# A change to a kernel

A Trainium2 kernel in Tile. Each change is traced through the code before it is run; then its result is given, and at the end why.

## The kernel

This version passes the check below. Parts that the changes do not touch are left out, as marked.

~~~python
import math
from contextlib import ExitStack
import concourse.bass as bass
import concourse.tile as tile
from concourse import mybir
from concourse.masks import make_identity
from concourse._compat import with_exitstack
F32 = mybir.dt.float32
AF = mybir.ActivationFunctionType
ALU = mybir.AluOpType
AX = mybir.AxisListType
PSUM = bass.MemoryType.PSUM
DRAM = bass.MemoryType.DRAM
P = 128
NEG = -1e30
BIG = 3.0e38
def bcast(ap, axis, n):
    ap = ap.unsqueeze(axis)
    shape = list(ap.shape)
    shape[axis] = n
    return ap.broadcast_to(shape)
@with_exitstack
def general_kernel(
# ... lines 24 to 36 left out
    wbT: bass.AP,
# ... lines 38 to 43 left out
    w_outT: bass.AP,
    b_out: bass.AP,
    out: bass.AP,
):
    nc = tc.nc
    S, I, C = x.shape
    CZ = z.shape[2]
    H = wbT.shape[1]
    D0 = C // H
    H1, D1, BAND = 4, 64, 16
    G = 32
    GE = C // G
    NB = I // P
    KC = C // P
# ... lines 58 to 62 left out
    const = ctx.enter_context(tc.tile_pool(name="const", bufs=1))
# ... lines 64 to 66 left out
    ones = const.tile([P, P], F32, name="ones")
    nc.vector.memset(ones, 1.0)
# ... lines 69 to 80 left out
    def load_row(src, name):
        n = src.shape[0]
        t = const.tile([P, n], F32, name=name)
        nc.sync.dma_start(t, src.unsqueeze(0).broadcast_to([P, n]))
# ... lines 85 to 107 left out
    def gn_finish(st, nj, pool, psum, tag):
# ... lines 109 to 113 left out
        ps = psum.tile([P, 512], F32, name=f"gps_{tag}", tag="mm")
# ... lines 115 to 121 left out
        ps2 = psum.tile([P, 512], F32, name=f"gps2_{tag}", tag="mm")
# ... lines 123 to 128 left out
        for dst, src in ((M, mu), (R, rs)):
# ... lines 130 to 137 left out
    GA = min(16, S)
# ... lines 139 to 145 left out
    w_out = load_chunks(w_outT, C, "w_out")
    wb = const.tile([CZ, H], F32, name="wb")
    nc.sync.dma_start(wb, wbT)
# ... lines 149 to 156 left out
    bout_r = load_row(b_out, "bout_r")
# ... lines 158 to 163 left out
    with tc.tile_pool(name="pre", bufs=2) as pre, tc.tile_pool(
        name="pre1", bufs=1
    ) as pre1, tc.tile_pool(name="pre_ps", bufs=2, space=PSUM) as pps:
        lnb_w = pre1.tile([P, KC, P], F32, name="lnb_w")
        for k in range(KC):
            nc.vector.tensor_scalar_mul(lnb_w[:, k, :], ones, lnb_c[:, k : k + 1])
        for w, dst in ((wq, qb), (wk, kb)):
            for m in range(KC):
                ps = pps.tile([P, 512], F32, name="b_ps", tag="mm")
# ... lines 173 to 179 left out
        ps = pps.tile([P, 512], F32, name="b_ps", tag="mm")
# ... lines 181 to 184 left out
        nc.vector.tensor_scalar_mul(lzb_w, ones, lzb_c)
        ps = pps.tile([P, 512], F32, name="b_ps", tag="mm")
        nc.tensor.matmul(ps[:, :H], lzb_w, wb, start=True, stop=True)
# ... lines 188 to 193 left out
        nc.vector.tensor_scalar_mul(wb, wb, lzw_c)
# ... lines 195 to 197 left out
        nga = S // GA
        st0 = pre1.tile([P, G, nga, 6], F32, name="st0")
        JB = 32
        zjobs = [(b, j) for b in range(NB) for j in range(0, I, JB)]
        def z_front(b, j0):
            zt = pre.tile([P, JB, CZ], F32, name="zt", tag="zt", bufs=3)
            nc.sync.dma_start(zt, z[b * P : (b + 1) * P, j0 : j0 + JB, :])
            st = pre.tile([P, JB, 6], F32, name="zst", tag="zst")
            for j in range(JB):
                nc.vector.bn_stats(st[:, j, :], zt[:, j, :])
            mu = pre.tile([P, JB], F32, name="zmu", tag="zmu")
            df = pre.tile([P, JB], F32, name="zdf", tag="zdf")
            var = pre.tile([P, JB], F32, name="zvar", tag="zvar")
            nc.vector.tensor_add(mu, st[:, :, 1], st[:, :, 4])
            nc.vector.tensor_scalar_mul(mu, mu, 0.5)
            nc.vector.tensor_sub(df, st[:, :, 1], st[:, :, 4])
            nc.vector.scalar_tensor_tensor(df, df, 0.25, df, ALU.mult, ALU.mult)
            nc.vector.tensor_add(var, st[:, :, 2], st[:, :, 5])
            nc.vector.scalar_tensor_tensor(var, var, 1.0 / CZ, df, ALU.mult, ALU.add)
            nc.vector.tensor_scalar_add(var, var, 1e-5)
            nc.gpsimd.tensor_tensor(zt, zt, bcast(mu, 2, CZ), ALU.subtract)
            rs = pre.tile([P, JB], F32, name="zrs", tag="zrs")
            nt = pre.tile([P, JB], F32, name="znt", tag="znt")
            nc.scalar.activation(rs, var, AF.Sqrt)
            nc.vector.reciprocal(rs, rs)
            nc.vector.tensor_mul(nt, rs, rs)
            nc.vector.tensor_mul(nt, nt, var)
            nc.vector.tensor_scalar(nt, nt, -0.5, 1.5, ALU.mult, ALU.add)
            nc.vector.tensor_mul(rs, rs, nt)
            return zt, rs
        def z_back(b, j0, zt, rs):
            ps_b = pps.tile([P, JB, H], F32, name="ps_b", tag="bias")
            def project(q, zT):
                for a in range(4):
                    nc.tensor.matmul(ps_b[:, q * 4 + a, :], zT[:, a, :], wb, start=True, stop=True)
            last = None
            for q in range(JB // 4):
                ps_t = pps.tile([P, 512], F32, name="ps_t", tag="zT", bufs=3)
                for a in range(4):
                    nc.tensor.transpose(ps_t[:, a * P : (a + 1) * P], zt[:, q * 4 + a, :], ident)
# ... lines 238 to 248 left out
        per = -(-len(zjobs) // nga)
        behind = None
        for j in range(nga):
# ... lines 252 to 254 left out
            for job in zjobs[j * per : (j + 1) * per]:
                front = z_front(*job)
                if behind is not None:
                    z_back(*behind)
                behind = (*job, *front)
        z_back(*behind)
        M0, R0 = gn_finish(st0, nga, pre1, pps, "l0")
# ... lines 262 to 270 left out
    ) as ps_s, tc.tile_pool(name="ps_t", bufs=2, space=PSUM) as ps_t, tc.tile_pool(
        name="ps_o", bufs=1, space=PSUM
    ) as ps_o:
        def mm(name):
            return ps_mm.tile([P, 512], F32, name=name, tag="mm")
        def prep(p, d):
# ... lines 277 to 280 left out
            nc.sync.dma_start(mj, mask[s0 : s0 + 2, :].unsqueeze(0).broadcast_to([P, 2, I]))
# ... lines 282 to 285 left out
            yield
# ... lines 287 to 295 left out
            yield
# ... lines 297 to 301 left out
            yield
            xgT = sb.tile([P, KC, N2], F32, name="xgT", tag="xgT", bufs=1)
            xnT = sb.tile([P, KC, N2], F32, name="xnT", tag="xnT")
            for dst, src in ((xgT, xg), (xnT, xn)):
                for k in range(KC):
                    ps = mm("ps_x")
# ... lines 308 to 310 left out
                    yield
# ... lines 312 to 314 left out
            for w, src, dst, kind in ((wq, xnT, qT, 0), (wk, xnT, kT, 1), (wg, xgT, gT, 2)):
                for m in range(KC):
                    ps = mm("ps_p")
# ... lines 318 to 327 left out
                    yield
            v = sb.tile([P, 2, NB, C], F32, name="v", tag="v")
            for r in range(2):
                ps = mm("ps_v")
# ... lines 332 to 341 left out
                yield
# ... lines 343 to 350 left out
            yield
# ... lines 352 to 359 left out
        def scores(d, r, hs, row):
# ... lines 361 to 363 left out
            for b in range(NB):
                for h in hs:
                    c, q = divmod(h, P // D0)
                    rs = slice(q * D0, (q + 1) * D0)
# ... lines 368 to 410 left out
        def finish_row(d, r, row, xo):
# ... lines 412 to 416 left out
            ps = mm("ps_r")
# ... lines 418 to 430 left out
            ps = mm("ps_y")
# ... lines 432 to 441 left out
        for _ in prep(0, d):
            pass
        xo = None
        for p in range(NP):
# ... lines 446 to 450 left out
            def drain1():
                r_, h_, e_ = pend1.pop(0)
                pend2.append((r_, h_, values(h_, e_)))
            def drain2():
                r_, h_, eT_ = pend2.pop(0)
# ... lines 456 to 463 left out
            for r, h in work:
                if h == 0:
                    rws.append(
# ... lines 467 to 476 left out
                next(ahead, None)
# ... lines 478 to 485 left out
            for _ in ahead:
# ... lines 487 to 513 left out
    ) as ps_s, tc.tile_pool(name="ps1_t", bufs=2, space=PSUM) as ps_t, tc.tile_pool(
        name="ps1_o", bufs=1, space=PSUM
    ) as ps_o:
        def mm1(name):
            return ps_mm.tile([P, 512], F32, name=name, tag="mm")
        def prep1(p, d):
# ... lines 520 to 524 left out
            nc.gpsimd.tensor_tensor(xt, xt, bcast(bout_r, 1, 2 * NB), ALU.add)
            d["xb"] = xt
            yield
            xgT = sb.tile([P, KC, N2], F32, name="xgT1", tag="xgT")
            for k in range(KC):
                ps = mm1("ps_x1")
# ... lines 531 to 533 left out
                yield
            qT = sb.tile([P, KC, N2], F32, name="qT1", tag="qT")
            kT = sb.tile([P, KC, N2], F32, name="kT1", tag="kT")
            for n, dst in ((0, qT), (1, kT)):
                for m in range(KC):
                    ps = mm1("ps_p1")
# ... lines 540 to 547 left out
                    yield
            v = sb.tile([P, 2, NB, C], F32, name="v1", tag="v")
            vm = sb.tile([KM, 2, C], F32, name="vm1", tag="vm")
            for r in range(2):
                ps = mm1("ps_v1")
# ... lines 553 to 562 left out
                yield
            ps = mm1("ps_vm")
# ... lines 565 to 574 left out
            yield
        def scores1(d, r, c):
# ... lines 577 to 583 left out
            pss = [ps_s.tile([P, 512], F32, name="ps_sc1", tag="s") for _ in range(2)]
            for q0, nq, k0, nk, at in wins:
                for q in range(2):
                    rs = slice(q * D1, (q + 1) * D1)
# ... lines 588 to 635 left out
        def apply1(d, r, c, o, eT, emT):
            for q in range(2):
                hs = slice((2 * c + q) * D1, (2 * c + q + 1) * D1)
# ... lines 639 to 643 left out
        def finish1(d, r, o, yo):
            oT = sb.tile([P, KC, I], F32, name="oT1", tag="oT")
            nc.vector.tensor_copy(oT, o)
            ps = mm1("ps_y1")
            for b in range(NB):
                for k in range(KC):
                    nc.tensor.matmul(
                        ps[:, b * C : (b + 1) * C], oT[:, k, b * P : (b + 1) * P], w_out[:, k, :],
# ... lines 652 to 658 left out
        for _ in prep1(0, d):
            pass
        for p in range(NP):
# ... lines 662 to 665 left out
            def step1():
                r_, c_, e_ = pend1.pop(0)
                pend2.append((r_, c_, values1(*e_)))
            def step2():
                r_, c_, eT_ = pend2.pop(0)
# ... lines 671 to 675 left out
            for r in range(2):
                for c in range(KC):
                    pend1.append((r, c, scores1(d, r, c)))
                    for _ in range(3):
                        next(ahead, None)
# ... lines 681 to 688 left out
            for _ in ahead:
                pass
            nc.sync.dma_start(rows(out, 2 * p, 2), yo)
            d = nxt
@with_exitstack
def fast_kernel(
    ctx: ExitStack,
    tc: tile.TileContext,
    x: bass.AP,
    z: bass.AP,
    mask: bass.AP,
    maskT: bass.AP,
    ln_m_w: bass.AP,
    ln_m_b: bass.AP,
    ln_z_w: bass.AP,
    ln_z_b: bass.AP,
    wqT: bass.AP,
    wkT: bass.AP,
    wvT: bass.AP,
    wbT: bass.AP,
    wgT: bass.AP,
    bg: bass.AP,
    woT: bass.AP,
    bo: bass.AP,
    w_inT: bass.AP,
    b_in: bass.AP,
    w_outT: bass.AP,
    b_out: bass.AP,
    out: bass.AP,
    verdict: bass.AP,
):
    nc = tc.nc
    S, I, C = x.shape
    CZ = z.shape[2]
    H = wbT.shape[1]
    D0 = C // H
    H1, D1, BAND = 4, 64, 16
    G = 32
    GE = C // G
    NB = I // P
    KC = C // P
    NP = S // 2
    N2 = 2 * I
    assert (I, C, CZ, H, D0, NB, KC) == (256, 256, 128, 8, 32, 2, 2)
    QS = 1.0 / math.sqrt(D0)
    QS1 = 1.0 / math.sqrt(D1)
    const = ctx.enter_context(tc.tile_pool(name="const", bufs=1))
    dram = ctx.enter_context(tc.tile_pool(name="dram", bufs=1, space=DRAM))
    ident = const.tile([P, P], F32, name="ident")
    make_identity(nc, ident)
    ones = const.tile([P, P], F32, name="ones")
    nc.vector.memset(ones, 1.0)
    avg = const.tile([P, P], F32, name="avg")
# ... lines 742 to 759 stand in the diff
            nc.vector.bn_stats(st[:, g, j, :], src_tile[:, :, g * GE : (g + 1) * GE])
    def gn_merge(src_tile, n, run, j, pool):
        if j == 0:
            gn_stats(src_tile, n, run, 0)
            return
        st = pool.tile([P, G, 1, 6], F32, name="gst", tag="gst", bufs=2)
        d = pool.tile([P, G, 2], F32, name="gd", tag="gd", bufs=2)
        d2 = pool.tile([P, G, 2], F32, name="gd2", tag="gd2", bufs=2)
        gn_stats(src_tile, n, st, 0)
        new = st.rearrange("p g a (h f) -> p g (a h) f", f=3)
        old = run.rearrange("p g a (h f) -> p g (a h) f", f=3)
        each = n * GE / 2
        nc.vector.tensor_sub(d, new[:, :, :, 1], old[:, :, :, 1])
        nc.vector.scalar_tensor_tensor(d2, d, each * j / (j + 1), d, ALU.mult, ALU.mult)
        nc.vector.tensor_add(d2, d2, new[:, :, :, 2])
        nc.vector.tensor_add(old[:, :, :, 2], old[:, :, :, 2], d2)
        nc.vector.scalar_tensor_tensor(
            old[:, :, :, 1], d, 1.0 / (j + 1), old[:, :, :, 1], ALU.mult, ALU.add
        )
        nc.vector.tensor_add(old[:, :, :, 0], old[:, :, :, 0], new[:, :, :, 0])
    def gn_finish(st, nj, pool, psum, tag):
        mv = pool.tile([P, G, 2], F32, name=f"mv_{tag}", tag="gn_mv")
        for g in range(G):
            nc.vector.bn_aggr(mv[:, g, :], st[:, g, :, :].rearrange("p a b -> p (a b)"))
        mean_p = pool.tile([P, G], F32, name=f"mean_{tag}", tag="gn_a")
        nc.vector.tensor_copy(mean_p, mv[:, :, 0])
        ps = psum.tile([P, 512], F32, name=f"gps_{tag}", tag="mm")
        nc.tensor.matmul(ps[:, :G], avg, mean_p, start=True, stop=True)
        mu = pool.tile([P, G], F32, name=f"mu_{tag}", tag="gn_b")
        nc.vector.tensor_copy(mu, ps[:, :G])
        d = pool.tile([P, G], F32, name=f"d_{tag}", tag="gn_c")
        nc.vector.tensor_sub(d, mean_p, mu)
        nc.vector.tensor_mul(d, d, d)
        nc.vector.tensor_add(d, d, mv[:, :, 1])
        ps2 = psum.tile([P, 512], F32, name=f"gps2_{tag}", tag="mm")
        nc.tensor.matmul(ps2[:, :G], avg, d, start=True, stop=True)
        rs = pool.tile([P, G], F32, name=f"rs_{tag}", tag="gn_d")
        nc.vector.tensor_scalar_add(rs, ps2[:, :G], 1e-5)
        nc.gpsimd.tensor_tensor(rs, rs, mhalf[:, :G], ALU.pow)
        M = const.tile([P, C], F32, name=f"M_{tag}")
        R = const.tile([P, C], F32, name=f"R_{tag}")
        for dst, src in ((M, mu), (R, rs)):
            nc.vector.tensor_copy(dst.rearrange("p (g e) -> p g e", e=GE), bcast(src, 2, GE))
        return M, R
    def gn_apply(dst, src, M, R):
        n = src.shape[1]
        nc.gpsimd.tensor_tensor(dst, src, bcast(M, 1, n), ALU.subtract)
        nc.gpsimd.tensor_tensor(dst, dst, bcast(R, 1, n), ALU.mult)
    def rows(ap, s0, n):
        return ap[s0 : s0 + n].rearrange("s (b p) c -> p (s b) c", p=P)
    GA = min(16, S)
    eb = const.tile([P, H, NB, I], F32, name="eb")
    lnb_c = load_col(ln_m_b, "lnb_c")
    wq = load_chunks(wqT, C, "wq")
# ... lines 814 to 820 stand in the diff
    wg = load_chunks(wgT, C, "wg")
    wo = load_chunks(woT, C, "wo")
    w_in = load_chunks(w_inT, 3 * C, "w_in")
    w_out = const.tile([P, KC, C], F32, name="w_out")
# ... lines 825 to 841 stand in the diff
    vb_r = const.tile([P, C], F32, name="vb_r")
    bz_r = const.tile([P, H], F32, name="bz_r")
    ok = const.tile([P, 32], F32, name="ok")
    done = []
    def check(src, lo, hi, pool):
        n = src.shape[1]
        a = pool.tile([P, 512], F32, name="chk", tag="chk", bufs=1)[:, :n]
        nc.vector.tensor_scalar(a, src, lo, None, ALU.is_gt)
        nc.vector.scalar_tensor_tensor(a, src, hi, a, ALU.is_lt, ALU.mult)
        nc.vector.tensor_reduce(ok[:, len(done) : len(done) + 1], a, AX.X, ALU.min)
        done.append(src)
    def group_pairs(src, g):
        return src[:, :, g * GE : (g + 2) * GE].rearrange("p n (h e) -> p n e h", h=2)
    def moments_steps(run, n, pool, psum, tag):
        ps = psum.tile([P, 512], F32, name=f"gps_{tag}", tag="mm")
        mean_p = pool.tile([P, G], F32, name=f"mean_{tag}", tag="gn_a", bufs=1)
        nc.vector.tensor_copy(mean_p, run[:, :, 1])
        nc.tensor.matmul(ps[:, :G], avg, mean_p, start=True, stop=True)
        yield
        mu = pool.tile([P, G], F32, name=f"mu_{tag}", tag="gn_b", bufs=1)
        nc.vector.tensor_copy(mu, ps[:, :G])
        d = pool.tile([P, G], F32, name=f"d_{tag}", tag="gn_c", bufs=1)
        nc.vector.tensor_sub(d, mean_p, mu)
        nc.vector.tensor_mul(d, d, d)
        nc.vector.scalar_tensor_tensor(d, run[:, :, 2], 1.0 / n, d, ALU.mult, ALU.add)
        ps2 = psum.tile([P, 512], F32, name=f"gps2_{tag}", tag="mm")
        nc.tensor.matmul(ps2[:, :G], avg, d, start=True, stop=True)
        yield
        rs = pool.tile([P, G], F32, name=f"rs_{tag}", tag="gn_d", bufs=1)
        nc.vector.tensor_scalar_add(rs, ps2[:, :G], 1e-5)
        nc.gpsimd.tensor_tensor(rs, rs, mhalf[:, :G], ALU.pow)
        yield
        M = const.tile([P, C], F32, name=f"M_{tag}")
        R = const.tile([P, C], F32, name=f"R_{tag}")
        for dst, src in ((M, mu), (R, rs)):
            nc.vector.tensor_copy(dst.rearrange("p (g e) -> p g e", e=GE), bcast(src, 2, GE))
        yield M, R
    pz = tc.alloc_tile_pool(name="pre_z", bufs=1, side="right")
    px = tc.alloc_tile_pool(name="pre_x", bufs=1, side="left")
    ps_mm = tc.alloc_tile_pool(name="ps_mm", bufs=2, space=PSUM)
    pps = tc.alloc_tile_pool(name="pre_ps", bufs=2, space=PSUM)
    def mm(name):
        return ps_mm.tile([P, 512], F32, name=name, tag="mm")
    def weights():
        lnb_w = pz.tile([P, KC, P], F32, name="lnb_w")
        for k in range(KC):
            nc.vector.tensor_scalar_mul(lnb_w[:, k, :], ones, lnb_c[:, k : k + 1])
        for w, dst in ((wq, qb), (wk, kb)):
            pss = []
            for m in range(KC):
                ps = mm("b_ps")
                for k in range(KC):
                    nc.tensor.matmul(
                        ps[:, 0:1], w[:, k, m * P : (m + 1) * P], lnb_c[:, k : k + 1],
                        start=(k == 0), stop=(k == KC - 1),
                    )
                pss.append(ps)
            yield
            for m in range(KC):
                nc.vector.tensor_copy(dst[:, m : m + 1], pss[m][:, 0:1])
        nc.vector.tensor_scalar_mul(qb, qb, QS)
        ps_v = mm("b_ps")
        for k in range(KC):
            nc.tensor.matmul(ps_v[:, :C], lnb_w[:, k, :], wv[:, k, :], start=(k == 0), stop=(k == KC - 1))
        lzb_w = pz.tile([P, P], F32, name="lzb_w")
        nc.vector.tensor_scalar_mul(lzb_w, ones, lzb_c)
        ps_z = mm("b_ps")
        nc.tensor.matmul(ps_z[:, :H], lzb_w, wb, start=True, stop=True)
        yield
        nc.vector.tensor_copy(vb_r, ps_v[:, :C])
        nc.vector.tensor_copy(bz_r, ps_z[:, :H])
        for k in range(KC):
            nc.vector.tensor_scalar(wq[:, k, :], wq[:, k, :], lnw_c[:, k : k + 1], QS, ALU.mult, ALU.mult)
            nc.vector.tensor_scalar_mul(wk[:, k, :], wk[:, k, :], lnw_c[:, k : k + 1])
            nc.vector.tensor_scalar_mul(wv[:, k, :], wv[:, k, :], lnw_c[:, k : k + 1])
        nc.vector.tensor_scalar_mul(wb, wb, lzw_c)
        for ws in ((wq, wk), (wv,)):
            pss = []
            for w in ws:
                ps = mm("b_ps")
                for k in range(KC):
                    nc.tensor.matmul(ps[:, :C], avg, w[:, k, :], start=(k == 0), stop=(k == KC - 1))
                pss.append(ps)
            if ws == (wv,):
                ps_b = mm("b_ps")
                nc.tensor.matmul(ps_b[:, :H], avg, wb, start=True, stop=True)
            yield
            for w, ps in zip(ws, pss):
                for k in range(KC):
                    nc.vector.scalar_tensor_tensor(w[:, k, :], ps[:, :C], -1.0 / KC, w[:, k, :], ALU.mult, ALU.add)
        nc.vector.tensor_sub(wb, wb, ps_b[:, :H])
        nc.vector.memset(wbz, 0.0)
        for j in range(4):
            nc.vector.tensor_copy(wbz[:, j, j, :], wb)
        yield
        for k in range(KC):
            nc.vector.tensor_scalar_mul(w_in[:, k, 0:C], w_in[:, k, 0:C], QS1)
        nc.vector.tensor_scalar_mul(bin_c[:, 0:KC], bin_c[:, 0:KC], QS1)
        nc.vector.tensor_scalar_mul(bg_c, bg_c, 0.5)
        nc.vector.tensor_scalar_mul(wo.rearrange("p k n -> p (k n)"), wo.rearrange("p k n -> p (k n)"), 0.5)
    nga = S // GA
    st0 = pz.tile([P, nga, G, 3], F32, name="st0")
    IB, IS = 32, 64
# ... lines 945 to 960 stand in the diff
                mark(i // (IB // 4))
            nc.vector.bn_stats(
                st[:, i : i + 2, :].rearrange("p i f -> p (i f)"),
                zt[:, i : i + 2, :].rearrange("p i c -> p c i"),
            )
        at = i0 % IS
        if at == 0:
            zrs = pz.tile([P, IS], F32, name="zrs", tag="zrs", bufs=3)
        rs = zrs[:, at : at + IB]
        nc.vector.tensor_scalar(rs, st[:, :, 2], 1.0 / CZ, 1e-5, ALU.mult, ALU.add)
        nc.gpsimd.tensor_tensor(rs, rs, mhalf[:, :IB], ALU.pow)
        return zt, zrs
    def z_back(b, i0, zt, rs):
        nonlocal turned
        at = i0 % IS
        for j in range(at // 16, (at + IB) // 16):
            zTs = []
            for g in range(4):
                ps_t = pps.tile([P, 512], F32, name="ps_t", tag="zT", bufs=3)
                i = (4 * j + g) * 4 - at
                for a in range(4):
                    nc.tensor.transpose(ps_t[:, a * P : (a + 1) * P], zt[:, i + a, :], ident)
                zT = pz.tile([P, 512], F32, name="zT", tag="zT", bufs=10)
                nc.scalar.copy(zT, ps_t)
                zTs.append(zT)
            z_project()
            turned = (b, i0 - at, rs, j, zTs)
    def z_project():
        nonlocal turned, ps_b
        if turned is None:
            return
        (b, i0, rs, j, zTs), turned = turned, None
        if j == 0:
            ps_b = pps.tile([P, 512], F32, name="ps_b", tag="bias", bufs=1)
        for g in range(4):
            nc.tensor.matmul(
                ps_b[32 * g : 32 * (g + 1), :], wbz[:, j].rearrange("p a h -> p (a h)"), zTs[g],
                start=(j == 0), stop=(j == 3),
            )
        if j == 1:
            z_exp()
        if j < 3:
            return
        bT = pz.tile([P, 512], F32, name="bT", tag="bT", bufs=2)
        nc.scalar.copy(bT, ps_b)
        ps_k = pps.tile([P, 4, 4, 4, H], F32, name="ps_k", tag="keys", bufs=1)
        for a in range(4):
            nc.tensor.transpose(
                ps_k[:, a].rearrange("p g j h -> p (g j h)"), bT[:, a * P : (a + 1) * P], ident
            )
        bt = pz.tile([P, IS, H], F32, name="bt", tag="bt", bufs=2)
        for j in range(4):
            q = slice(j * 16, (j + 1) * 16)
            nc.vector.tensor_tensor(
                bt[:, q, :].rearrange("p (g a) h -> p g a h", g=4), ps_k[:, :, :, j, :].rearrange("p a g h -> p g a h"),
                bcast(rs[:, q].rearrange("p (g a) -> p g a", g=4), 3, H), ALU.mult,
            )
        weighed.append((b, i0, bt))
    def z_exp():
        while weighed:
            b, i0, bt = weighed.pop()
            for h in range(H):
                nc.scalar.activation(
                    eb[:, h, :, b * P + i0 // NB : b * P + (i0 + IS) // NB],
                    bt[:, :, h].rearrange("p (u b) -> p b u", b=NB), AF.Exp, bias=bz_r[:, h : h + 1],
                )
    def x_block(j):
# ... lines 1028 to 1035 stand in the diff
        run = pz.tile([P, G, 3], F32, name="run0")
        d = pz.tile([P, nga, G], F32, name="run0_d")
        nc.vector.tensor_reduce(run[:, :, 1], st0[:, :, :, 1].rearrange("p j g -> p g j"), AX.X, ALU.add)
        nc.vector.tensor_scalar_mul(run[:, :, 1], run[:, :, 1], 1.0 / nga)
        nc.vector.tensor_tensor(d, st0[:, :, :, 1], bcast(run[:, :, 1], 1, nga), ALU.subtract)
        nc.vector.scalar_tensor_tensor(d, d, float(each), d, ALU.mult, ALU.mult)
        nc.vector.tensor_tensor(d, d, st0[:, :, :, 2], ALU.add)
        nc.vector.tensor_reduce(run[:, :, 2], d.rearrange("p j g -> p g j"), AX.X, ALU.add)
        return moments_steps(run, nga * each, pz, ps_mm, "l0")
    GB = min(8, S)
    HQ = P // D0
    NT = 2 * NB
    x1 = [dram.tile([GB, I, C], F32, name=f"x1_{j}") for j in range(S // GB)]
    rs_d = [dram.tile([NT * P], F32, name=f"rs_d{p}") for p in range(NP)]
    rsum = dram.tile([NP, HQ, 2, KC, I], F32, name="rsum")
    st1 = const.tile([P, G, 3], F32, name="st1")
    RC = 2 * KC
    pick = const.tile([P, RC, RC, D0 // RC], F32, name="pick")
    nc.vector.memset(pick, 0.0)
    for n in range(RC):
        nc.vector.memset(pick[:, n, n, :], 1.0)
    class Pair:
        def __init__(self, p):
            self.p = p
            self.oT = {}
            self.xt = la.tile([P, NT, C], F32, name="xt", tag="xt", bufs=5)
            nc.sync.dma_start(
                self.xt.rearrange("p (s b) c -> p s (b c)", b=NB),
                x[2 * p : 2 * p + 2].rearrange("s (p b) c -> p s (b c)", b=NB),
            )
        def centre(self):
            self.xg = la.tile([P, NT, C], F32, name="xg", tag="xg", bufs=2)
            nc.gpsimd.tensor_tensor(self.xg, self.xt, bcast(M0, 1, NT), ALU.subtract)
        def scale(self):
            nc.gpsimd.tensor_tensor(self.xg, self.xg, bcast(R0, 1, NT), ALU.mult)
        def residual(self):
            nc.gpsimd.tensor_tensor(self.xt, self.xt, bcast(bo_r, 1, NT), ALU.add)
        def moments(self, r):
            if r == 0:
                self.st = la.tile([P, NT, 6], F32, name="lst", tag="lst", bufs=2)
                self.mv = la.tile([P, NT, 2], F32, name="lmv", tag="lmv", bufs=2)
            for t in range(r * NB, (r + 1) * NB):
                nc.vector.bn_stats(self.st[:, t, :], self.xg[:, t, :])
            if r == 0:
                return
            for t in range(NT):
                nc.vector.bn_aggr(self.mv[:, t, :], self.st[:, t, :])
            self.rs = la.tile([P, NT], F32, name="lrs", tag="lrs", bufs=2)
            nc.vector.tensor_scalar_add(self.rs, self.mv[:, :, 1], 1e-5)
        def root(self):
            nc.gpsimd.tensor_tensor(self.rs, self.rs, mhalf[:, :NT], ALU.pow)
        def send(self, queue=nc.sync):
            queue.dma_start(rs_d[self.p].rearrange("(t p) -> p t", p=P), self.rs)
        def fetch(self, queue=nc.sync):
            self.rs_r = la.tile([P, NT * P], F32, name="rs_r", tag="rs_r", bufs=2)
            queue.dma_start(self.rs_r, rs_d[self.p].unsqueeze(0).broadcast_to([P, NT * P]))
# ... lines 1092 to 1107 left out
        def project(self, which, m):
# ... lines 1109 to 1116 left out
            ps = mm("ps_p")
# ... lines 1118 to 1125 left out
        def values(self, r):
            if r == 0:
                self.v = la.tile([P, 2, NB, C], F32, name="v", tag="v", bufs=2)
            self.ps_v = mm("ps_v")
# ... lines 1130 to 1141 left out
        def scores(self, r, c):
            self.pss = [ps_s.tile([P, 2, NB, I], F32, name="ps_sc", tag="s") for _ in range(2)]
            for b in range(NB):
                for q in range(HQ):
                    rs = slice(q * D0, (q + 1) * D0)
# ... lines 1147 to 1155 left out
        def add_bias(self, r, c, pss):
            es = []
            for a in range(2):
# ... lines 1159 to 1161 left out
                es.append(e)
            eb2 = []
            for a in range(2):
                t = lb.tile([P, 2, I], F32, name="eboth", tag=f"eboth{a}", bufs=2)
                nc.gpsimd.tensor_tensor(t, es[a][:, :, 0, :], es[a][:, :, 1, :], ALU.add)
                eb2.append(t)
# ... lines 1168 to 1189 left out
        def invert(self):
# ... lines 1191 to 1196 left out
            for q in range(HQ):
                nc.sync.dma_start(
                    self.rvb[q * D0 : (q + 1) * D0].rearrange("p r c i -> p (r c i)"),
                    rsum[self.p, q].rearrange("r c i -> (r c i)").unsqueeze(0).broadcast_to([D0, RC * I]),
# ... lines 1201 to 1203 left out
        def out_row(self, r):
            nonlocal xo
# ... lines 1206 to 1208 left out
            self.ps_y = mm("ps_y")
# ... lines 1210 to 1229 left out
    def moments_of(src, j):
        new = st1 if j == 0 else lb.tile([P, G, 3], F32, name="gst", tag="gst", bufs=2)
        for g in range(0, G, 2):
            later.append(lambda g=g: nc.vector.bn_stats(
# ... lines 1234 to 1240 left out
            nc.vector.tensor_sub(d, new[:, :, 1], st1[:, :, 1])
            nc.vector.scalar_tensor_tensor(d2, d, each * j / (j + 1), d, ALU.mult, ALU.mult)
            nc.vector.tensor_add(d2, d2, new[:, :, 2])
            nc.vector.tensor_add(st1[:, :, 2], st1[:, :, 2], d2)
            nc.vector.scalar_tensor_tensor(
                st1[:, :, 1], d, 1.0 / (j + 1), st1[:, :, 1], ALU.mult, ALU.add
            )
        later.append(merge)
    def some(n):
        for _ in range(min(n, len(later))):
            later.pop(0)()
    def nothing(*_):
        pass
    class Nobody:
        def __getattr__(self, name):
            return nothing
    def pair(p):
        return Pair(p) if p < NP else Nobody()
    turned, weighed = None, []
    zrs = ps_b = la = lb = ps_s = ps_o = M0 = R0 = None
    now = nxt = nn = None
    steps = None
    def begin():
        nonlocal steps
        steps = x_moments()
        next(steps)
    def take():
        nonlocal la, now
        px.release()
        la = tc.alloc_tile_pool(name="l0_early", bufs=1, side="left", reuse_waits="tile")
        now = pair(0)
    def norm():
        nonlocal M0, R0, nxt
        M0, R0 = next(steps)
        now.centre()
        now.scale()
        nxt = pair(1)
    def weigh():
        nonlocal nn
        now.moments(0)
        now.moments(1)
        now.root()
        nn = pair(2)
    plan = {
        (0, 4): begin, (1, 1): lambda: next(steps), (1, 3): lambda: next(steps), (1, 4): take, (2, 3): norm,
        (3, 4): weigh,
        (5, 3): lambda: now.send(nc.scalar),
        (6, 4): lambda: now.turn([mm("ps_x") for _ in range(KC)]),
        (7, 2): lambda: now.fetch(nc.scalar),
        (7, 4): lambda: now.normal(),
# ... lines 1291 to 1309 stand in the diff
                    ended = n
            mark(4)
        assert not plan
        z_back(*behind)
        z_project()
        z_exp()
        now.project("qT", 0)
        now.project("kT", 0)
        for f in ("centre", "scale"):
            getattr(nxt, f)()
        for r in range(2):
            nxt.moments(r)
    pps.release()
    pz.release()
    lb = tc.alloc_tile_pool(name="l0_late", bufs=1, side="right", reuse_waits="tile")
    ps_s = tc.alloc_tile_pool(name="ps_s", bufs=2, space=PSUM, reuse_waits="tile")
    ps_o = tc.alloc_tile_pool(name="ps_o", bufs=1, space=PSUM, reuse_waits="tile")
    ov = ps_o.tile([P, I], F32, name="ps_ov")
    su = ps_o.tile([P, I], F32, name="ps_su")
    with tc.manual_schedule():
        old = was = Nobody()
        es = nn3 = None
        for p in range(NP):
            nxt.root()
            nxt.send()
            ps = now.scores(0, 0)
            e = now.add_bias(0, 0, ps)
            was.apply(1, 1, es)
            was.gate(1, 1)
            was.invert()
            nxt.fetch()
            nn.centre()
            if p == 0:
                nxt.residual()
            now.project("qT", 1)
            now.project("kT", 1)
            some(1)
            now.values(0)
            now.keep_values(0)
            es = e
            ps = now.scores(0, 1)
            e = now.add_bias(0, 1, ps)
            nn.scale()
            if p == 0:
                now.residual()
            now.apply(0, 0, es)
            now.project("gT", 0)
            now.gate(0, 0)
            old.out_row(1)
            some(1)
# ... lines 1360 to 1373 left out
            es = e
            ps = now.scores(1, 1)
            e = now.add_bias(1, 1, ps)
            was.normalize(1)
            nn.residual()
            now.apply(1, 0, es)
            now.gate(1, 0)
            nxt.project("qT", 0)
            nxt.project("kT", 0)
            nn.moments(1)
            some(3)
            was.out_row(0)
            was.keep_row(0)
            es = e
            old, was, now, nxt, nn = was, now, nxt, nn, nn3
        was.apply(1, 1, es)
        was.gate(1, 1)
        was.invert()
        old.out_row(1)
        old.keep_row(1)
        for r in range(2):
            was.normalize(r)
            was.out_row(r)
            was.keep_row(r)
        some(len(later))
    *_, (M1, R1) = moments_steps(st1, S * NB * GE, lb, ps_mm, "l1")
    for pool in (lb, la, ps_o, ps_s, ps_mm):
        pool.release()
    KB, NK = 64, I // 64
    W = KB + 2 * BAND
    def q0(k):
        return min(max(k * KB - BAND, 0), I - W)
    def half(k):
        return slice((k % 2) * KB, (k % 2 + 1) * KB)
    bw = const.tile([P, NK // 2, W], F32, name="bw")
    nc.gpsimd.memset(bw, 1.0)
    for k in range(NK):
        off = q0(k) - k * KB
        for sign in (1, -1):
            nc.gpsimd.affine_select(
                out=bw[half(k), k // 2, :], in_=bw[half(k), k // 2, :], compare_op=ALU.is_ge, fill=0.0,
                base=BAND + sign * off, pattern=[[sign, W]], channel_multiplier=-sign,
            )
    DH = P // H1
    LATE = 8
    rsum1 = dram.tile([NP, H1, 2, I], F32, name="rsum1")
    with tc.tile_pool(name="l1", bufs=2) as sb, tc.tile_pool(
        name="l1s", bufs=4
    ) as sm, tc.tile_pool(name="ps1_mm", bufs=2, space=PSUM) as ps_mm, tc.tile_pool(
        name="ps1_s", bufs=1, space=PSUM
    ) as ps_s, tc.tile_pool(name="ps1_o", bufs=1, space=PSUM) as ps_o:
        def mm1(name):
            return ps_mm.tile([P, 512], F32, name=name, tag="mm")
        bv_w = const.tile([P, KC, P], F32, name="bv_w")
        for k in range(KC):
            nc.vector.tensor_scalar_mul(bv_w[:, k, :], ones, bv_c[:, k : k + 1])
        ps = mm1("ps_bo")
        for k in range(KC):
            nc.tensor.matmul(ps[:, :C], bv_w[:, k, :], w_out[:, k, :], start=(k == 0), stop=(k == KC - 1))
        nc.vector.tensor_add(bout_r, bout_r, ps[:, :C])
        nM1 = const.tile([P, KC], F32, name="nM1")
        R1c = const.tile([P, KC], F32, name="R1c")
        for k in range(KC):
            ps = mm1("ps_mr")
            for n, src in enumerate((M1, R1)):
                nc.tensor.transpose(ps[:, n * P : (n + 1) * P], src[:, k * P : (k + 1) * P], ident)
            nc.vector.tensor_scalar_mul(nM1[:, k : k + 1], ps[:, 0:1], -1.0)
            nc.vector.tensor_copy(R1c[:, k : k + 1], ps[:, P : P + 1])
            nc.vector.tensor_scalar_mul(w_in[:, k, :], w_in[:, k, :], R1c[:, k : k + 1])
        o_eo = [ps_o.tile([P, 2, I], F32, name=f"ps_o1_{n}", tag=f"o{n}") for n in range(2)]
        su_eo = [ps_o.tile([P, I], F32, name=f"ps_su1_{n}", tag=f"su{n}") for n in range(2)]
        for n in range(2):
            nc.vector.memset(o_eo[n], 0.0)
            nc.vector.memset(su_eo[n], 0.0)
        class Pair1:
            def __init__(self, p):
                self.p = p
                s0 = 2 * p
                self.xt = sb.tile([P, 2 * NB, C], F32, name="xt1", tag="xt", bufs=4)
                nc.sync.dma_start(self.xt, rows(x1[s0 // GB], s0 % GB, 2))
                self.es, self.oT = {}, {}
            def turn(self, k):
                if k == 0:
                    self.xgT = sb.tile([P, KC, N2], F32, name="xgT1", tag="xgT")
                ps = mm1("ps_x1")
                for t in range(2 * NB):
                    nc.tensor.transpose(ps[:, t * P : (t + 1) * P], self.xt[:, t, k * P : (k + 1) * P], ident)
                nc.scalar.activation(self.xgT[:, k, :], ps, AF.Identity, bias=nM1[:, k : k + 1])
                if k == KC - 1:
                    nc.gpsimd.tensor_tensor(self.xt, self.xt, bcast(bout_r, 1, 2 * NB), ALU.add)
            def project(self, which, m):
                n = ("qT", "kT").index(which)
                if m == 0:
                    setattr(self, which, sb.tile([P, KC, N2], F32, name=f"{which}1", tag=which))
                ps = mm1("ps_p1")
                for k in range(KC):
                    nc.tensor.matmul(
                        ps, w_in[:, k, n * C + m * P : n * C + (m + 1) * P], self.xgT[:, k, :],
                        start=(k == 0), stop=(k == KC - 1),
                    )
                nc.scalar.activation(
                    getattr(self, which)[:, m, :], ps, AF.Identity, bias=bin_c[:, n * KC + m : n * KC + m + 1]
                )
            def values(self, r):
                if r == 0:
                    self.v = sb.tile([P, 2, NB, C], F32, name="v1", tag="v")
                ps = mm1("ps_v1")
                for b in range(NB):
                    t = r * NB + b
                    for k in range(KC):
                        nc.tensor.matmul(
                            ps[:, b * C : (b + 1) * C], self.xgT[:, k, t * P : (t + 1) * P], w_in[:, k, 2 * C : 3 * C],
                            start=(k == 0), stop=(k == KC - 1),
                        )
                nc.scalar.copy(self.v[:, r, :, :].rearrange("p b c -> p (b c)"), ps)
            def scores(self, r):
                ps = ps_s.tile([P, 2, 512], F32, name="ps_sc1", tag="s")
                at = lambda q, c, j: ps[:, q, (c * 2 + j) * W : (c * 2 + j + 1) * W]
                for c in range(KC):
                    for k in range(NK):
                        for q in range(2):
                            rs = slice(q * D1, (q + 1) * D1)
# ... lines 1496 to 1509 left out
            def apply(self, r):
                e = self.es[r]
                for a in range(3):
                    for j in range(NK // 2):
                        for h in range(H1):
                            for k in (2 * j, 2 * j + 1):
                                at = slice(h * DH, (h + 1) * DH)
                                n = k % 2
                                to = o_eo[n][at, a, q0(k) : q0(k) + W] if a < 2 else su_eo[n][at, q0(k) : q0(k) + W]
                                w = (self.v[half(k), r, j, h * D1 + a * DH : h * D1 + (a + 1) * DH] if a < 2
                                     else ones[half(k), :DH])
# ... lines 1521 to 1542 left out
            def out_row(self, r):
                if r == 0:
                    self.yo = sb.tile([P, 2 * NB, C], F32, name="yo", tag="yo")
                ps = mm1("ps_y1")
                for b in range(NB):
                    for k in range(KC):
                        nc.tensor.matmul(
                            ps[:, b * C : (b + 1) * C], self.oT[r][:, k, b * P : (b + 1) * P], w_out[:, k, :],
# ... lines 1551 to 1564 left out
        def check_all(src, lo, hi):
            for i in range(0, src.shape[1], 512):
                n = min(512, src.shape[1] - i)
                checks.append(lambda i=i, n=n: check(src[:, i : i + n], lo, hi, sm))
# ... lines 1569 to 1587 left out
        with tc.manual_schedule():
            was = Nobody()
            for p in range(NP - 1):
# ... lines 1591 to 1610 left out
                if checks and p > 0:
                    checks.pop(0)()
# ... lines 1613 to 1630 left out
        ps = mm1("ok_ps")
        nc.tensor.matmul(ps[:, 0:1], ones, tot, start=True, stop=True)
# ... lines 1633 to 1642 left out
def kernel(**inputs):
# ... lines 1644 to 1654 left out
    first = lambda a: a[0]
    x_shape = tuple(inputs["x"].shape)
    given = [
        ("x", laid("x", first)),
        ("z", laid("L0_conv_z", first)),
        ("mask", laid("L0_conv_msa_mask", first)),
# ... lines 1661 to 1668 left out
        ("wbT", laid("L0_conv_Wb", t)),
# ... lines 1670 to 1675 left out
        ("w_outT", laid("L1_conv_w_out", t)),
# ... lines 1677 to 1680 left out
    for name, a in given:
        arrays[f"in_{name}_dram"] = a
        args.append(
            nc.dram_tensor(f"in_{name}_dram", a.shape, _mybir.dt.from_np(a.dtype), kind="ExternalInput").ap()
        )
    args.append(nc.dram_tensor("out_0_dram", x_shape[1:], _mybir.dt.float32, kind="ExternalOutput").ap())
# ... lines 1687 to 1690 left out
~~~

## The check

Each version is built for the chip and then run in the instruction-level simulator with its race detector on. The run must end, and the outputs must be finite and agree with the reference within bounds. A version can fail by a data race, a semaphore race, a deadlock, NaN or inf, wrong values, a read of memory that it has not written, or a refusal by the build. The simulator fills memory that was never written with NaN and refuses most reads of bytes that still belong to an earlier tile. Tile gives a tile its slot at its first write; tiles of one tag take their slots in the order in which the code first writes them, while other ready work may be reordered; a deadlock over slots is found when the kernel is built. The race detector takes semaphore waits and drains, with what follows from them, as order. Queue order serves between TensorE's matmuls and transposes, except in the row-tile case below; on another engine it does not order a compute instruction's write after an earlier compute instruction's read, whatever the distance. It also counts as data races, when nothing orders them, two engines on one PSUM bank and 32-partition quadrant, reads included; two matmuls from different row tiles of one tiling mode into one bank and quadrant; and two Pool instructions in which different Q7 cores both read or both write the same 16 partitions, the cores being counted from each operand's start partition. A wait on an engine's compute instruction covers its earlier compute instructions. Most reads of SBUF or PSUM bytes last written under another tensor's name are refused, padding included.

## Change 1, to the kernel above

~~~diff
--- before.py
+++ after.py
@@ -742,18 +742,22 @@
     nc.vector.memset(avg, 1.0 / P)
     mhalf = const.tile([P, 64], F32, name="mhalf")
     nc.vector.memset(mhalf, -0.5)
+    queued = []
+    def load(n):
+        for _ in range(min(n, len(queued))):
+            nc.scalar.dma_start(*queued.pop(0))
     def load_chunks(src, n, name):
         t = const.tile([P, src.shape[0] // P, n], F32, name=name)
-        nc.scalar.dma_start(t, src.rearrange("(k p) n -> p k n", p=P))
+        queued.append((t, src.rearrange("(k p) n -> p k n", p=P)))
         return t
     def load_col(src, name):
         t = const.tile([P, src.shape[0] // P], F32, name=name)
-        nc.scalar.dma_start(t, src.rearrange("(k p) -> p k", p=P))
+        queued.append((t, src.rearrange("(k p) -> p k", p=P)))
         return t
     def load_row(src, name):
         n = src.shape[0]
         t = const.tile([P, n], F32, name=name)
-        nc.scalar.dma_start(t, src.unsqueeze(0).broadcast_to([P, n]))
+        queued.append((t, src.unsqueeze(0).broadcast_to([P, n])))
         return t
     def gn_stats(src_tile, n, st, j):
         for g in range(G):
@@ -814,7 +818,7 @@
     wk = load_chunks(wkT, C, "wk")
     wv = load_chunks(wvT, C, "wv")
     wb = const.tile([CZ, H], F32, name="wb")
-    nc.scalar.dma_start(wb, wbT)
+    queued.append((wb, wbT))
     lnw_c = load_col(ln_m_w, "lnw_c")
     lzw_c = load_col(ln_z_w, "lzw_c")
     lzb_c = load_col(ln_z_b, "lzb_c")
@@ -825,17 +829,17 @@
     for a in range(KC):
         for h in range(H1):
             n = P // H1
-            nc.scalar.dma_start(w_out[h * n : (h + 1) * n, a, :], w_outT[(2 * h + a) * n : (2 * h + a + 1) * n, :])
+            queued.append((w_out[h * n : (h + 1) * n, a, :], w_outT[(2 * h + a) * n : (2 * h + a + 1) * n, :]))
     bg_c = load_col(bg, "bg_c")
     bin_c = load_col(b_in[0 : 2 * C], "bin_c")
     bo_r = load_row(bo, "bo_r")
     bv_c = const.tile([P, KC], F32, name="bv_c")
     for h in range(H1):
         n = P // H1
-        nc.scalar.dma_start(
+        queued.append((
             bv_c[h * n : (h + 1) * n, :],
             b_in[2 * C + h * D1 : 2 * C + (h + 1) * D1].rearrange("(a i) -> i a", i=n),
-        )
+        ))
     bout_r = load_row(b_out, "bout_r")
     qb = const.tile([P, KC], F32, name="qb")
     kb = const.tile([P, KC], F32, name="kb")
@@ -945,16 +949,17 @@
     zjobs = [(b, i) for b in range(NB) for i in range(0, I, IB)]
     z_rows = z.rearrange("(u t) (p b) c -> t p u (b c)", t=NB, b=NB)
     wbz = pz.tile([P, 4, 4, H], F32, name="wbz")
-    def z_front(b, i0, first):
-        nonlocal zrs
+    def z_load(b, i0, parts=1):
         zt = pz.tile([P, IB, CZ], F32, name="zt", tag="zt", bufs=3)
-        n = 2 if first else 1
-        for u in range(n):
-            part = slice(u * IB // n, (u + 1) * IB // n)
+        for u in range(parts):
+            part = slice(u * IB // parts, (u + 1) * IB // parts)
             nc.sync.dma_start(
                 zt[:, part].rearrange("p (u b) c -> p u (b c)", b=NB),
                 z_rows[b, :, (i0 + part.start) // NB : (i0 + part.stop) // NB, :],
             )
+        return zt
+    def z_front(b, i0, zt):
+        nonlocal zrs
         st = pz.tile([P, IB, 3], F32, name="zst", tag="zst", bufs=2)
         for i in range(0, IB, 2):
             if i % (IB // 4) == 0 and i:
@@ -1028,8 +1033,6 @@
         xa = px.tile([P, GA * NB, C], F32, name="xa", tag="xa", bufs=2)
         nc.sync.dma_start(xa, x[j * GA : (j + 1) * GA].rearrange("s i c -> (s i) c").rearrange("(p n) c -> p n c", p=P))
         for g in range(0, G, 2):
-            if g % (G // 4) == 0 and g:
-                next(prepare, None)
             nc.vector.bn_stats(st0[:, j, g : g + 2, :].rearrange("p g f -> p (g f)"), group_pairs(xa, g))
     def x_moments():
         each = GA * NB * GE
@@ -1291,19 +1294,27 @@
     }
     ended = None
     def mark(quarter):
-        if n > 0:
+        if n == 1 or (n, quarter) == (6, 4):
             next(prepare, None)
         if ended is not None:
             plan.pop((n - ended, quarter), nothing)()
     behind, nx, n = None, 0, 0
     prepare = weights()
     with tc.manual_schedule():
+        zts = [z_load(*zjobs[0], 2)]
+        load(8)
+        zts.append(z_load(*zjobs[1]))
         for n, job in enumerate(zjobs):
-            front = z_front(*job, n == 0)
+            front = z_front(*job, zts.pop(0) if zts else z_load(*job))
+            if n == 0:
+                next(prepare)
+                next(prepare)
+            else:
+                load(4)
             if behind is not None:
                 z_back(*behind)
             behind = (*job, *front)
-            if nx < nga and nx * 9 <= n * nga:
+            if nx < n and nx < nga:
                 x_block(nx)
                 nx += 1
                 if nx == nga:
~~~

### Trace

1. The hunks in order.
   - Hunk 1 adds the list `queued` and `load(n)`. The three helper loaders append to the list where they used to issue on `nc.scalar`.
   - Hunk 2 appends the load of `wb`.
   - Hunk 3 appends the `w_out` slices (8), the `bv_c` slices (4) and, through the helpers, `bg_c`, `bin_c`, `bo_r` and `bout_r`.
   - Hunk 4 splits `z_front` into `z_load` (tile `zt`, tag `zt`, bufs 3) and `z_front`.
   - Hunk 5 removes the `next(prepare, None)` from `x_block`.
   - Hunk 6 changes when `mark` advances `prepare`, loads two z tiles early, calls `load(8)` and `load(4)`, advances `prepare` twice at n = 0, and moves the `x_block` condition to `nx < n`.

2. Queue order. The list runs lnb_c, wq, wk, wv, wb, lnw_c, lzw_c, lzb_c (8). Then come wg, wo, w_in (11), eight `w_out` slices (`KC * H1` = 2*4, to 19), bg_c, bin_c, bo_r (22), four `bv_c` slices (26) and bout_r (27). `load(8)` issues exactly the first eight. From n = 1 on, `load(4)` issues four per trip:
   - n = 1: wg, wo, w_in and one `w_out` slice.
   - n = 2: four `w_out` slices.
   - n = 3: the last three `w_out` slices and bg_c.
   - n = 4: bin_c, bo_r and two `bv_c` slices.
   - n = 5: the last three entries.

   There are NB * I / IB = 2*8 = 16 jobs, so the list is empty after n = 5.

3. Do the early parts of `weights()` read loaded tiles? The first segment reads `lnb_c` and `wq`, the second `wk`, and the third `wv`, `lzb_c` and `wb`. The fourth reads `lnw_c` and `lzw_c`. All eight are issued by `load(8)` before `next(prepare)` first runs, so Tile sees the writer first and adds the wait. This closes at `load(8)`.

4. Is the last segment of `weights()` after its loads? It scales `w_in`, `bin_c`, `bg_c` and `wo`, the latest of which is issued at n = 4. It runs on the seventh advance. Advances come twice at n = 0, four times at n = 1 and once at `(n, quarter) == (6, 4)`. The seventh is at n = 6, which is after n = 4, so the scaling follows the loads.

5. Slots of `zt`. Tiles 0 and 1 are written before the loop, and trip n = 2 writes tile 2. At n = 3 the fourth tile needs the slot of tile 0, whose last reader is `z_back(0)` at trip n = 1. That lies earlier in the program, so no cycle arises. `zts.pop(0) if zts else z_load(*job)` hands out tiles 0 and 1 in order and then loads fresh ones.

6. The yields of `weights()`, counted by hand:
   - Yields 1 and 2 are in the `(wq, qb), (wk, kb)` loop.
   - Yield 3 follows `ps_z`.
   - Yields 4 and 5 are in `for ws in ((wq, wk), (wv,))`.
   - After yield 5 come `nc.vector.tensor_sub(wb, wb, ps_b[:, :H])`, `nc.vector.memset(wbz, 0.0)` and the four copies into `wbz[:, j, j, :]`, then yield 6.

   So `wbz` gets its first write only in the sixth advance.

7. When is the sixth advance? At n = 0, `mark` does not advance, because the condition is `n == 1 or (n, quarter) == (6, 4)`. The two explicit `next(prepare)` reach yield 2. At n = 1, `z_front` runs i = 0, 2, ..., 30 and calls `mark` where `i % 8 == 0 and i`, that is at i = 8, 16 and 24. These three calls reach yields 3, 4 and 5. The fourth call of that trip is `mark(4)` at the foot of the loop body, and it reaches yield 6.

8. Does anything read `wbz` before that `mark(4)`? After `z_front` in trip n = 1 come `load(4)` and then `if behind is not None: z_back(*behind)`. `behind` is job 0 from trip n = 0, so `z_back(0, 0, ...)` runs now. There `at` = 0 and the loop is `range(0, 2)`.
   - j = 0: four groups of transposes and copies, then `z_project()` returns because `turned is None`, and `turned` is set with j = 0.
   - j = 1: more transposes, then `z_project()` finds `turned` set and runs the matmul with `wbz[:, j].rearrange("p a h -> p (a h)")` for j = 0, `start=True`, into `ps_b`.

   The matmul reads 32 columns of `wbz` per group, four groups. The only writers of `wbz` are the memset and copies of step 6, which come later in this trip, at `mark(4)`.

9. Could another advance close the gap? `x_block` used to advance `prepare` at g = 8, 16 and 24. In the old code x_block(0) ran at n = 0 (`0 <= 0`), giving three advances, and three marks at n = 1 made six before `z_back(0)`. The new code has two and three, which is five. The `next` in `x_block` is deleted, and with `nx < n` block 0 runs at n = 1 after `z_back` anyway. `plan` cannot help, since `ended` is still None. The gap of one advance stands.

10. Could scheduling move the write forward? The loop is inside `tc.manual_schedule()`. Even under reordering, a read traced before any writer has no dependence on a later write; the later memset would instead be a write after that read. The read therefore meets bytes that nothing wrote under `wbz`. The tile has no slot before its first write, so the read meets either an unplaced tile or unwritten bytes.

11. Remaining places. `x_block` at trips n = 1, 2, ... sets `ended` after the last block, and `plan` entries follow relative to it. The value of S is not printed, so the end position cannot be formed, but nothing there precedes trip n = 1. The z DMA on `nc.sync` and the weight DMAs on `nc.scalar` write separate tiles.

12. Weighing. One fault is certain on every schedule: the projection matmuls of job 0 read `wbz` one advance before the memset and copies that create it. It comes early, in trip n = 1. The simulator would see a never-written operand there. The build could refuse it first because the tile is not placed, which is the smaller possibility; NaN from the fill is another form of the same fault. The forecast is a read of memory that was never written.

Verdict before the run: it reads memory that it has not written, or goes out of bounds (chance of passing: 4 in 100).

### Result

The version read memory that it had not written, or went out of bounds.

~~~text
RuntimeError: Attempt to read data for sbuf tensor wbz_111 (id: 35) accessed memory that's uninitialized
~~~

## Trying a fix

Steps 6 to 9 already found this fault. The message names the SBUF tensor `wbz_111`, id 35: its bytes are read by the matmul in `z_project`, called from `z_back(0, ...)` at n = 1, while the memset and copies stand in the sixth advance of `prepare`, at `mark(4)`.

~~~diff
--- before.py
+++ after.py
@@ -1295,5 +1295,5 @@
     ended = None
     def mark(quarter):
-        if n == 1 or (n, quarter) == (6, 4):
+        if (n == 1 and quarter < 4) or (n, quarter) == (6, 4):
             next(prepare, None)
         if ended is not None:
@@ -1308,4 +1308,5 @@
             front = z_front(*job, zts.pop(0) if zts else z_load(*job))
             if n == 0:
+                next(prepare)
                 next(prepare)
                 next(prepare)
~~~

Three advances at n = 0 and three marks inside `z_front` at n = 1 make six before `z_back(0)`, so `wbz` is written first. Excluding quarter 4 keeps the seventh advance at (6, 4), after the load of `bin_c` at n = 4. Of the loaded tiles, the third segment reads only `wv`, `lzb_c` and `wb`, all within `load(8)`, and it holds two `mm` tiles. The remaining risk is a second fault around the earlier `x_block` trips and `plan`. Chance of passing: 86 in 100.

The patched version passed the check.

The run confirms that six advances before `z_back(0, ...)` cure the fault and that the seventh may stay at (6, 4); the patched version was not run on a chip. No wait or barrier is added by hand. It gives up the change's places for four segments: the third moves from n = 1 to n = 0, and the fourth to sixth each move one mark earlier within n = 1. Putting back the `next` of `x_block` would not serve, since block 0 now follows `z_back`. Neither hunk was run alone.

## Why change 1 failed

The rule is that in code outside `For_i` loops, as here, a tile's writer has to be traced before its reader; there Tile can order a read only after writes already traced. It rests on the check's text on memory never written, and on the refusal.

Before the change, three advances from `x_block(0)` at n = 0 and three marks at n = 1 made six. The change left two in place of those first three.

The values would be wrong in hardware too (inferred, not run): the code issues the bias projection before its weights exist, so it multiplies by whatever bytes SBUF holds there.

The trace in hindsight. Steps 6 to 9 decided it, and their counts hold, the old six included.

The run settles the doubt left in steps 10 and 12: the build accepted the kernel and the simulator refused the read as uninitialized, so neither a build refusal nor NaN came first.

The counts behind the other closures also hold: 27 queued loads, the last issued at n = 5, and the seventh advance at `(6, 4)`. Step 11 left the place of the `plan` entries open because S is not printed. The pass of the patched version shows that the check finds no second fault there, though it does not give S.

To carry over. When a change moves or removes the `next` calls that step a setup generator, count the advances made before each consumer and compare them with the yield after which the consumed tile is first written. When adding an advance, check also that no later segment moves ahead of the loads it reads.
